# A change to a kernel

A Trainium2 kernel in raw Bass. Each change is traced through the code before it is run; then its result is given, and at the end why.

## The inputs

From the reference program:

~~~python
kernel_name = 'mk_adaln_ffn_d1_seqx_r4_30d875'
~~~

The reference program's inputs, by name, type and shape:

~~~text
x: float32 [2, 1024, 256]
cond_1024: float32 [2, 256]
L0_cond_weight: float32 [256, 256]
L0_ffn_router_w: float32 [8, 256]
L0_ffn_router_b: float32 [8]
L0_ffn_lang_w: float32 [4, 256]
L0_ffn_lang_b: float32 [4]
L0_ffn_w1: float32 [8, 256, 1024]
L0_ffn_b1: float32 [8, 1024]
L0_ffn_w2: float32 [8, 1024, 256]
L0_ffn_b2: float32 [8, 256]
~~~

## The kernel

This version passes the check below. Parts that the changes do not touch are left out, as marked.

~~~python
from contextlib import ExitStack
import concourse.bass as bass
from concourse import mybir
F32, F16, I32, U32 = mybir.dt.float32, mybir.dt.float16, mybir.dt.int32, mybir.dt.uint32
ALU, ACT, AX = mybir.AluOpType, mybir.ActivationFunctionType, mybir.AxisListType
RED = bass.bass_isa.ReduceOp
P = 128
NB, SEQ, D = 2, 1024, 256
E, L, F = 8, 4, 1024
NR = E + L
N = NB * SEQ
T = N // P
TB = T // NB
K = 2
NT = N * K // P + E - 1
KD, KF = D // P, F // P
GH = KF // 2
ROW = D + E
EPS = 1e-8
# ... lines 20 to 29 stand in the diff
C_GELU, C_H, C_O, C_P, NCUR = KF, KF + 1, KF + 2, KF + 3, KF + 4
def adaln_moe(nc, x, cond, cw, rw, rb, lw, lb, w1, b1, w2, b2, out):
    y_rows = nc.dram_tensor("y_rows", (N + P, ROW), F32, kind="Internal").ap()
    x_tiles = x.rearrange("b (t p) d -> p (b t) d", p=P)
    w1_v = w1.rearrange("e (k p) f -> e p k f", p=P)
    w2_v = w2.rearrange("e (c p) d -> e p c d", p=P)
    ctx = ExitStack()
    with ctx:
        def sb(name, shape, dt=F32):
            return ctx.enter_context(nc.sbuf_tensor(name, shape, dt))
        def sem(name):
            return ctx.enter_context(nc.semaphore(name))
        wsp = sb("wsp", [P, E, 4 * HALF], F16)
        stage = sb("stage", [P, SLOTS, HALF])
        pay = sb("pay", [P, T * ROW])
        onehot = sb("onehot", [P, K * T * P], F16)
        b2bc = sb("b2bc", [P, E, D])
        tilehot = sb("tilehot", [P, K * T, NT], F16)
        rows = sb("rows", [P, RING, ROW])
        scratch = wsp[:, E - 2, :].bitcast(F32)
        xin = wsp[:, E - 1, :].bitcast(F32).rearrange("p (t d) -> p t d", t=T)
# ... lines 51 to 55 left out
        W = carve(KD * D).rearrange("p (k d) -> p k d", k=KD)
        WT = carve(KD * D).rearrange("p (o i) -> p o i", o=KD)
# ... lines 58 to 60 left out
        ident = sb("ident", [P, P])
        tri = sb("tri", [P, P], F16)
        ones = sb("ones", [P, P], F16)
        iota = sb("iota", [P, P], I32)
        first = sb("first", [P, E], I32)
        home = sb("home", [P, E], I32)
        tok1 = sb("tok1", [P, T], I32)
        padi = sb("padi", [P, 1], I32)
        padf = sb("padf", [P, 1])
        tiles_i = sb("tiles_i", [1, NT - E, E], I32)
        te = sb("te", [1, NT], I32)
        condT = sb("condT", [P, KD, NB])
        ys = sb("ys", [P, KD, NB])
        ysq = sb("ysq", [P, KD, NB])
        RL = sb("RL", [NR, D])
        biasr = sb("biasr", [P, NR])
        R = sb("R", [P, KD, NR])
        Rd = sb("Rd", [P, NB, KD, NR])
        dv = sb("dv", [P, 5, KD * NB])
        dcol = sb("dcol", [P, KD, NB])
        b1r = sb("b1r", [E * KF, P])
        tab = sb("tab", [P, E, NCUR])
        cur = sb("cur", [P, RING, NCUR])
# ... lines 84 to 106 stand in the diff
        slot = sb("slot", [P, K, T])
        sloti = sb("sloti", [P, 3, K * T], I32)
        idx = sb("idx", [P, NT], U32)
        padv = sb("padv", [P, NT])
        warm = sb("warm", [P, 1])
# ... lines 112 to 122 left out
        eq, r2, oh = share(T, E), share(T, E), share(K, T, E)
        payv = pay[:, :].rearrange("p (t r) -> p t r", t=T)
        h32 = pay[:, 0:2 * GH * P].rearrange("p (g n) -> p g n", g=2)
        hsp = pay[:, 2 * GH * P:2 * GH * P + NH * GH * P].bitcast(F16).rearrange(
            "p (h s c n) -> p h s c n", h=NH, s=2, c=GH)
        ohv = onehot[:, :].rearrange("p (c s) -> p c s", s=P)
        xsp = onehot[:, 0:RING * 2 * D].rearrange("p (r s k n) -> p r s k n", r=RING, s=2, k=KD)
# ... lines 130 to 136 stand in the diff
        wt_psum = sem("wt_psum"); wt_ready = sem("wt_ready"); rb_psum = sem("rb_psum")
        sq_ready = sem("sq_ready"); v_psum = sem("v_psum"); v_ready = sem("v_ready"); v_root = sem("v_root")
        d_ready = sem("d_ready"); rd_ready = sem("rd_ready"); d_psum = sem("d_psum"); wr_psum = sem("wr_psum")
        wp_ready = sem("wp_ready"); b1_ready = sem("b1_ready"); b1_max = sem("b1_max")
        xt_psum = sem("xt_psum"); xt_ready = sem("xt_ready"); y_psum = sem("y_psum"); y_ready = sem("y_ready")
        y_sq = sem("y_sq"); ym_ready = sem("ym_ready"); y_max = sem("y_max")
        lang_in = sem("lang_in"); lang_exp = sem("lang_exp"); gap_in = sem("gap_in"); gap_exp = sem("gap_exp")
        picked = sem("picked"); p_ready = sem("p_ready"); ranked = sem("ranked"); hot_ready = sem("hot_ready")
        mapped = sem("mapped"); idx_ready = sem("idx_ready"); te_ready = sem("te_ready")
        w_sq = sem("w_sq"); w_max = sem("w_max"); w_scaled = sem("w_scaled"); w_hi = sem("w_hi"); w_split = sem("w_split")
        tab_ready = sem("tab_ready")
        dve_step = sem("dve_step")
# ... lines 149 to 189 stand in the diff
            g.memset(ident[:, :], 0.0).then_inc(consts, 1)
            g.memset(tri[:, :], 1.0).then_inc(consts, 1)
            g.memset(ones[:, :], 1.0).then_inc(consts, 1)
            g.iota(iota[:, :], pattern=[[1, P]], base=0, channel_multiplier=0).then_inc(consts, 1)
            g.iota(first[:, :], pattern=[[-1, E]], base=E, channel_multiplier=0).then_inc(consts, 1)
            g.iota(home[:, :], pattern=[[P, E]], base=0, channel_multiplier=0).then_inc(consts, 1)
            g.iota(tok1[:, :], pattern=[[P, T]], base=1, channel_multiplier=1).then_inc(consts, 1)
            g.iota(padi[:, :], pattern=[[0, 1]], base=N + 1, channel_multiplier=1).then_inc(consts, 1)
# ... lines 198 to 227 stand in the diff
                                     ).then_inc(gathered[j % RING], 16)
            pool.wait_ge(y_written, 16)
            pool.wait_ge(pads_out, 32)
            pool.wait_ge(idx_ready, 1)
            for j in range(RING):
# ... lines 233 to 241 stand in the diff
                g.indirect_dma_start(out=out, out_offset=bass.IndirectOffsetOnAxis(ap=idx[:, j:j + 1], axis=0),
                                     in_=outb[:, j % RING, :], in_offset=None,
                                     compute_op=ALU.add).then_inc(added, 16)
            pool.wait_ge(added, 16 * NT)
# ... lines 246 to 266 stand in the diff
                    last = mm(ps[:, 3, b * D + o * P:b * D + (o + 1) * P],
                              dcol[:, o, b:b + 1].broadcast_to([P, P]), ident[:, :], start=True, stop=True)
            last.then_inc(d_psum, 1)
            pe.wait_ge(rd_ready, 1)
            pe.wait_ge(wt_ready, 1)
            for b in range(NB):
                for k in range(KD):
                    for o in range(KD):
                        last = mm(ps[:, 4, (b * KD + k) * NR:(b * KD + k + 1) * NR], WT[:, o, k * P:(k + 1) * P],
                                  Rd[:, b, o, :], start=(o == 0), stop=(o == KD - 1))
            last.then_inc(wr_psum, 1)
            def transpose_x(t):
                if t % 4 == 0:
                    pe.wait_ge(x_in[t // 4], 16)
                if t >= 2:
                    pe.wait_ge(xt_ready, t - 1)
                for k in range(KD):
# ... lines 284 to 291 stand in the diff
                if t >= 2:
                    pe.wait_ge(y_ready, t - 1)
                for k in range(KD):
                    last = mm(ps[:, t % 2, 0:D + NR], xT[:, t % 2, k * P:(k + 1) * P], Wp[:, t // TB, k, :],
                              start=(k == 0), stop=(k == KD - 1))
                last.then_inc(y_psum, 1)
            pe.wait_ge(picked, 1)
            mm(ps[:, 2, 0:T * E], tri[:, :], M16[:, :, :].rearrange("p t e -> p (t e)"), start=True, stop=False)
            for t in range(T - 1):
                mm(ps[:, 2, (t + 1) * E:T * E].rearrange("p (a e) -> p a e", e=E), ones[:, :],
# ... lines 302 to 309 stand in the diff
                pe.wait_ge(gathered[u % RING], 16 * (i + 1 + u // RING))
                if not (isinstance(j, int) and j == 0):
                    pe.wait_ge(x_split, j)
# ... lines 313 to 383 stand in the diff
                    act.wait_ge(y_psum, t - 1)
                a.activation(xT[:, t % 2, :], ps[:, 5 + t % 2, 0:D], ACT.Copy).then_inc(xt_ready, 1)
                if t % 4 == 3:
                    c = t // 4
                    act.wait_ge(y_ready, t + 1)
# ... lines 389 to 422 stand in the diff
            steps = [0]
            def step(ins):
# ... lines 425 to 440 stand in the diff
            step(v.tensor_tensor(dv[:, 4, :], dv[:, 3, :], dv[:, 0, :], ALU.mult))
            step(v.tensor_scalar(dv[:, 3, :], dv[:, 4, :], -0.5, 1.5, ALU.mult, ALU.add))
            dve.wait_ge(v_ready, 1)
            v.tensor_tensor(dcol[:, :, :].rearrange("p o b -> p (o b)"), dv[:, 2, :], dv[:, 3, :],
                            ALU.mult).then_inc(d_ready, 1)
            dve.wait_ge(d_ready, 1)
            for b in range(NB):
                last = v.tensor_tensor(Rd[:, b, :, :], R[:, :, :], dcol[:, :, b:b + 1].broadcast_to([P, KD, NR]), ALU.mult)
            last.then_inc(rd_ready, 1)
            dve.wait_ge(d_psum, 1)
            for b in range(NB):
# ... lines 452 to 487 stand in the diff
            dve.wait_ge(y_ready, T)
            step(v.tensor_reduce(s1[:, 0, :], lang, AX.X, ALU.max))
            v.tensor_tensor(lpp[:, :, 0:L], lang, over(s1[:, 0, :], L), ALU.subtract).then_inc(lang_in, 1)
            dve.wait_ge(y_sq, 4)
            v.tensor_reduce(ysm[:, :], ysum[:, :], AX.X, ALU.max).then_inc(ym_ready, 1)
# ... lines 493 to 497 left out
            for q in range(E // L):
                last = v.scalar_tensor_tensor(out=route[:, :, q * L:(q + 1) * L], in0=le[:, :, :], scalar=0.1,
# ... lines 500 to 518 left out
            step(v.reciprocal(s1[:, 1, :], s1[:, 0, :]))
            step(v.tensor_tensor(s1[:, 2, :], s1[:, 5, :], s1[:, 1, :], ALU.mult))
            step(v.tensor_tensor(eq[:, :, :], oh[:, 0, :, :], over(s1[:, 1, :], E), ALU.mult))
            step(v.tensor_tensor(r2[:, :, :], oh[:, 1, :, :], over(s1[:, 2, :], E), ALU.mult))
            v.tensor_tensor(payv[:, :, D:ROW], eq[:, :, :], r2[:, :, :], ALU.add).then_inc(p_ready, 1)
# ... lines 524 to 547 stand in the diff
            for k in range(K):
# ... lines 549 to 590 stand in the diff
                dve.wait_ge(t_done, j + 1)
                if not (isinstance(j, int) and j < RING):
                    dve.wait_ge(o_ready, j - RING + 1)
                v.tensor_copy(cur[:, r, 0:C_P], tab[:, bass.ds(e, 1), 0:C_P].rearrange("p a c -> p (a c)"))
                v.tensor_copy(cur[:, r, C_P:NCUR], rows[:, r, bass.ds(e + D, 1)])
                v.tensor_scalar(xsp[:, r, 0, :, :].rearrange("p k n -> p (k n)"), ps[:, XB, 0:D], yscale[:, 0:1], None,
                                ALU.mult).then_inc(x_hi, 1)
                dve.wait_ge(x_hi, j + 1)
# ... lines 599 to 645 stand in the diff
        "L0_ffn_w1", "L0_ffn_b1", "L0_ffn_w2", "L0_ffn_b2"]
def kernel(**inputs):
    import numpy as _np
    import concourse.bacc as _bacc
# ... lines 650 to 661 left out
~~~

## The check

Each version is built for the chip and then run in the instruction-level simulator with its race detector on. The run must end, and the outputs must be finite and agree with the reference within bounds. A version can fail by a data race, a semaphore race, a deadlock, NaN or inf, wrong values, a read of memory that it has not written, or a refusal by the build. The simulator fills memory that was never written with NaN and refuses most reads of bytes that still belong to an earlier tile.

## Change 1, to the kernel above

~~~diff
--- before.py
+++ after.py
@@ -20,10 +20,15 @@
 HALF = KD * F
 SLOTS = 4
 RING = 3
+LAST = NT // RING - 1
+EARLY = 6
+PEELED = 2
 NH = 2 * RING
 BIG = 1e30
 FIELD_SCALE = 268 - 64
 FIELD_GELU = 27
+FIELD_MAX = 254
+ULP = float(1 << 23)
 FIELD_H = 389 - 128
 FIELD_HB = 267
 FIELD_O = 113 + 64
@@ -84,23 +89,23 @@
         wsum = sb("wsum", [P, 2 * E])
         wmax = sb("wmax", [P, 2 * E])
         wt = sb("wt", [P, 2 * E], I32)
-        wfield = sb("wfield", [P, 2 * E], I32)
         wscale = sb("wscale", [P, 2 * E])
         ysum = sb("ysum", [P, T // 4])
         ysm = sb("ysm", [P, 1])
         ymax = sb("ymax", [P, 1])
         yt = sb("yt", [P, 1], I32)
-        yfield = sb("yfield", [P, 1], I32)
         yscale = sb("yscale", [P, 1])
         bmx = sb("bmx", [P, E])
         bmax = sb("bmax", [P, E])
         bfield = sb("bfield", [P, E], I32)
-        fld = sb("fld", [P, 4, E])
-        fldi = sb("fldi", [P, 3, E], I32)
+        fld = sb("fld", [P, 2, E])
+        nfb = sb("nfb", [P, E])
+        yg = sb("yg", [P, 2])
         s1 = sb("s1", [P, 8, T])
         M16 = sb("M16", [P, T, E], F16)
         Mt = sb("Mt", [P, E], F16)
-        tl = sb("tl", [P, 6, E])
+        tl = sb("tl", [P, 4, L + E])
+        base = sb("base", [P, 3, E])
         tli = sb("tli", [P, 2, E], I32)
         cmp = sb("cmp", [1, NT - E, E])
         tef = sb("tef", [1, NT - E])
@@ -130,7 +135,7 @@
         outb = onehot[:, RING * 2 * D:RING * 4 * D].bitcast(F32).rearrange("p (r n) -> p r n", r=RING)
         ps = ctx.enter_context(nc.psum_tensor("ps", [P, 8, 512], F32))
         HB, OB, XB, MB = 0, 3, 6, 7
-        consts = sem("consts"); small_in = sem("small_in"); x_in = [sem(f"x_in{c}") for c in range(4)]
+        consts = sem("consts"); small_in = sem("small_in"); cond_in = sem("cond_in"); x_in = [sem(f"x_in{c}") for c in range(4)]
         w_in = [sem(f"w_in{i}") for i in range(SLOTS)]
         b2_in = sem("b2_in"); pads_out = sem("pads_out"); x_copied = sem("x_copied"); y_written = sem("y_written")
         zero_ready = sem("zero_ready")
@@ -149,41 +154,52 @@
         gathered = [sem(f"gathered{r}") for r in range(RING)]
         t_done = sem("t_done"); x_hi = sem("x_hi"); x_split = sem("x_split")
         l1_done = sem("l1_done"); gelu_done = sem("gelu_done"); h_hi = sem("h_hi"); h_split = sem("h_split")
-        l2_done = sem("l2_done"); o_read = sem("o_read"); o_ready = sem("o_ready"); added = sem("added")
+        l2_done = sem("l2_done"); o_sum = sem("o_sum"); o_read = sem("o_read"); o_ready = sem("o_ready"); added = sem("added")
+        def parts_of(n):
+            e = n // 2
+            if n % 2 == 0:
+                return [wsp[:, e, s * HALF:(s + 1) * HALF].rearrange("p (c d) -> p c d", d=D) for s in range(2)]
+            both = wsp[:, e, 2 * HALF:4 * HALF].rearrange("p (c s d) -> p c s d", c=KF, s=2)
+            return [both[:, :, s, :] for s in range(2)]
+        def staged(n):
+            return stage[:, n % SLOTS, :].rearrange("p (c d) -> p c d", d=D)
         def expert_of(eng, j):
+            if isinstance(j, int) and j < E:
+                return j
             return eng.value_load(te[0:1, bass.ds(j, 1)], min_val=0, max_val=E - 1)
         block = ctx.enter_context(nc.Block())
         @block.sync
         def _(sp):
-            sp.dma_start(W, cw.rearrange("(k p) d -> p k d", p=P)).then_inc(small_in, 16)
+            sp.dma_start(W, cw.rearrange("(k p) d -> p k d", p=P)).then_inc(cond_in, 16)
             for b in range(NB):
                 for k in range(KD):
                     sp.dma_start(condT[:, k, b:b + 1],
-                                 cond[b, k * P:(k + 1) * P].rearrange("(p a) -> p a", a=1)).then_inc(small_in, 16)
+                                 cond[b, k * P:(k + 1) * P].rearrange("(p a) -> p a", a=1)).then_inc(cond_in, 16)
             sp.dma_start(RL[0:E, :], rw).then_inc(small_in, 16)
             sp.dma_start(RL[E:NR, :], lw).then_inc(small_in, 16)
+            sp.dma_start(b1r[:, :], b1.rearrange("e (c p) -> (e c) p", p=P)).then_inc(small_in, 16)
             sp.dma_start(biasr[:, 0:E], rb.rearrange("(a n) -> a n", a=1).broadcast_to([P, E])).then_inc(small_in, 16)
             sp.dma_start(biasr[:, E:NR], lb.rearrange("(a n) -> a n", a=1).broadcast_to([P, L])).then_inc(small_in, 16)
-            sp.dma_start(b1r[:, :], b1.rearrange("e (c p) -> (e c) p", p=P)).then_inc(small_in, 16)
-            for c in range(4):
-                sp.dma_start(xin[:, 4 * c:4 * c + 4, :], x_tiles[:, 4 * c:4 * c + 4, :]).then_inc(x_in[c], 16)
-            for n in range(2 * E):
+            def load_weights(n):
                 if n >= SLOTS:
                     sp.wait_ge(w_split, n - SLOTS + 1)
                 src = (w1_v if n % 2 == 0 else w2_v)[n // 2]
                 dst = stage[:, n % SLOTS, :].rearrange("p (k f) -> p k f", k=KD if n % 2 == 0 else KF)
                 sp.dma_start(dst, src).then_inc(w_in[n % SLOTS], 16)
-                if n == 3:
+            for n in range(EARLY + SLOTS):
+                load_weights(n)
+                if n == 7:
                     sp.wait_ge(zero_ready, 1)
                     sp.dma_start(y_rows[N:N + P, :], rows[:, 0, :]).then_inc(pads_out, 16)
                     sp.dma_start(out[N:N + P, :], rows[:, 0, 0:D]).then_inc(pads_out, 16)
-                    sp.dma_start(out[0:N, :], x.rearrange("b s d -> (b s) d")).then_inc(x_copied, 16)
-                if n == 9:
-                    sp.wait_ge(p_ready, 1)
-                    sp.dma_start(y_rows[0:N, :].rearrange("(t p) r -> p t r", p=P), payv).then_inc(y_written, 16)
-                    sp.wait_ge(idx_ready, 1)
-                    sp.dma_start(b2bc[:, :, :].rearrange("p e d -> p (e d)"),
-                                 b2.rearrange("(a e) d -> a (e d)", a=1).broadcast_to([P, E * D])).then_inc(b2_in, 16)
+            sp.wait_ge(p_ready, 1)
+            sp.dma_start(y_rows[0:N, :].rearrange("(t p) r -> p t r", p=P), payv).then_inc(y_written, 16)
+            sp.dma_start(out[0:N, :], x.rearrange("b s d -> (b s) d")).then_inc(x_copied, 16)
+            sp.wait_ge(idx_ready, 1)
+            sp.dma_start(b2bc[:, :, :].rearrange("p e d -> p (e d)"),
+                         b2.rearrange("(a e) d -> a (e d)", a=1).broadcast_to([P, E * D])).then_inc(b2_in, 16)
+            for n in range(EARLY + SLOTS, 2 * E):
+                load_weights(n)
         @block.gpsimd
         def _(pool):
             g = nc.gpsimd
@@ -198,30 +214,32 @@
             g.iota(tiles_i[:, :, :], pattern=[[1, NT - E], [0, E]], base=0, channel_multiplier=0).then_inc(consts, 1)
             g.iota(te[:, 0:E], pattern=[[1, E]], base=0, channel_multiplier=0).then_inc(consts, 1)
             g.memset(lpp[:, :, L:L + 1], 0.0).then_inc(consts, 1)
+            g.memset(tl[:, :, 0:L], 0.0).then_inc(consts, 1)
             g.memset(rows[:, 0, :], 0.0).then_inc(zero_ready, 1)
-            pool.wait_ge(consts, 11)
+            pool.wait_ge(consts, 12)
             g.affine_select(out=ident[:, :], in_=ident[:, :], compare_op=ALU.not_equal, fill=1.0, base=0,
                             pattern=[[-1, P]], channel_multiplier=1).then_inc(consts, 1)
             g.affine_select(out=tri[:, :], in_=tri[:, :], compare_op=ALU.is_gt, fill=0.0, base=0,
                             pattern=[[1, P]], channel_multiplier=-1).then_inc(consts, 1)
             g.tensor_copy(padf[:, :], padi[:, :]).then_inc(consts, 1)
-            def split_hi(n):
-                e, o = n // 2, (n % 2) * 2 * HALF
+            def largest(n):
                 pool.wait_ge(w_sq, n + 1)
                 g.partition_all_reduce(wmax[:, n:n + 1], wsum[:, n:n + 1], P, RED.max).then_inc(w_max, 1)
-                if e == E - 2 and n % 2 == 0:
+            def split_hi(n):
+                if n + 1 < 2 * E:
+                    largest(n + 1)
+                if n == 2 * (E - 2):
                     pool.wait_ge(y_psum, T)
                 pool.wait_ge(w_scaled, n + 1)
-                g.tensor_scalar(wsp[:, e, o:o + HALF], stage[:, n % SLOTS, :], wscale[:, n:n + 1], 1.0,
+                g.tensor_scalar(parts_of(n)[0], staged(n), wscale[:, n:n + 1], 1.0,
                                 ALU.mult, ALU.mult).then_inc(w_hi, 1)
             pool.wait_ge(b1_ready, 1)
             g.partition_all_reduce(bmax[:, :], bmx[:, :], P, RED.max).then_inc(b1_max, 1)
-            for n in range(6):
+            largest(0)
+            for n in range(EARLY):
                 split_hi(n)
             pool.wait_ge(ym_ready, 1)
             g.partition_all_reduce(ymax[:, :], ysm[:, :], P, RED.max).then_inc(y_max, 1)
-            for n in range(6, 2 * E):
-                split_hi(n)
             def gather(j):
                 g.indirect_dma_start(out=rows[:, j % RING, :], out_offset=None, in_=y_rows,
                                      in_offset=bass.IndirectOffsetOnAxis(ap=idx[:, j:j + 1], axis=0)
@@ -233,9 +251,12 @@
                 gather(j)
             pool.wait_ge(x_copied, 16)
             for j in range(NT):
-                if j + RING < NT:
-                    pool.wait_ge(x_split, j + 1)
-                    gather(j + RING)
+                for n in range(EARLY + 2 * j, min(EARLY + 2 * j + 2, 2 * E)):
+                    split_hi(n)
+                for q in ([RING, RING + 1] if j == 0 else [j + RING + 1]):
+                    if q < NT:
+                        pool.wait_ge(x_split, q - RING + 1)
+                        gather(q)
                 pool.wait_ge(o_ready, j + 1)
                 if j:
                     pool.wait_ge(added, 16 * j)
@@ -246,21 +267,22 @@
         @block.tensor
         def _(pe):
             mm, tr = nc.tensor.matmul, nc.tensor.transpose
-            pe.wait_ge(consts, 14)
-            pe.wait_ge(small_in, 16 * 10)
+            pe.wait_ge(consts, 15)
+            pe.wait_ge(cond_in, 16 * 5)
             for o in range(KD):
                 for k in range(KD):
                     last = tr(ps[:, 0, (o * KD + k) * P:(o * KD + k + 1) * P], W[:, k, o * P:(o + 1) * P], ident[:, :])
             last.then_inc(wt_psum, 1)
-            for k in range(KD):
-                tr(ps[:, 1, k * NR:(k + 1) * NR], RL[:, k * P:(k + 1) * P], ident[0:NR, 0:NR])
-            tr(ps[:, 1, 64:64 + E * KF], b1r[:, :], ident[0:E * KF, 0:E * KF]).then_inc(rb_psum, 1)
             pe.wait_ge(sq_ready, 1)
             for o in range(KD):
                 for k in range(KD):
                     last = mm(ps[:, 2, o * NB:(o + 1) * NB], Wsq[:, k, o * P:(o + 1) * P], ysq[:, k, :],
                               start=(k == 0), stop=(k == KD - 1))
             last.then_inc(v_psum, 1)
+            pe.wait_ge(small_in, 16 * 5)
+            for k in range(KD):
+                tr(ps[:, 1, k * NR:(k + 1) * NR], RL[:, k * P:(k + 1) * P], ident[0:NR, 0:NR])
+            tr(ps[:, 1, 64:64 + E * KF], b1r[:, :], ident[0:E * KF, 0:E * KF]).then_inc(rb_psum, 1)
             pe.wait_ge(d_ready, 1)
             for b in range(NB):
                 for o in range(KD):
@@ -284,8 +306,9 @@
                     last = tr(ps[:, 5 + t % 2, k * P:(k + 1) * P], xin[:, t, k * P:(k + 1) * P], ident[:, :])
                 last.then_inc(xt_psum, 1)
             transpose_x(0)
-            pe.wait_ge(wp_ready, 1)
             for t in range(T):
+                if t % TB == 0:
+                    pe.wait_ge(wp_ready, t // TB + 1)
                 if t + 1 < T:
                     transpose_x(t + 1)
                 pe.wait_ge(xt_ready, t + 1)
@@ -302,8 +325,8 @@
                    M16[:, t:t + 1, :].broadcast_to([P, T - 1 - t, E]), start=False, stop=(t == T - 2))
             mm(ps[:, 3, 0:E], ones[:, :], Mt[:, :], start=True, stop=True).then_inc(ranked, 1)
             for c in range(K * T):
-                if c % T == 0:
-                    pe.wait_ge(hot_ready, c // T + 1)
+                if c == 0:
+                    pe.wait_ge(hot_ready, 1)
                 last = mm(ps[:, MB, 0:NT], ohv[:, c, :], tilehot[:, c, :], start=(c == 0), stop=(c == K * T - 1))
             last.then_inc(mapped, 1)
             def transpose_rows(j, i, u):
@@ -313,71 +336,80 @@
                 for k in range(KD):
                     last = tr(ps[:, XB, k * P:(k + 1) * P], rows[:, u % RING, k * P:(k + 1) * P], ident[:, :])
                 last.then_inc(t_done, 1)
-            def up(j, u):
-                e = expert_of(pe, j)
-                pe.wait_ge(w_split, 2 * e + 1)
-                pe.wait_ge(x_split, j + 1)
-                for gg in range(2):
-                    n = 2 * u + gg
-                    if not (isinstance(j, int) and 2 * j + gg < RING):
-                        pe.wait_ge(gelu_done, 2 * j + gg - 2)
-                    for c in range(GH):
-                        cc = gg * GH + c
-                        steps = [(w, s, k) for w, s in ((0, 0), (0, 1), (1, 0)) for k in range(KD)]
-                        for q, (w, s, k) in enumerate(steps):
-                            o = w * HALF + k * F + cc * P
-                            last = mm(ps[:, HB + n % RING, c * P:(c + 1) * P],
-                                      wsp[:, bass.ds(e, 1), o:o + P].rearrange("p a f -> p (a f)"),
-                                      xsp[:, u % RING, s, k, :], start=(q == 0), stop=(q == len(steps) - 1))
-                    last.then_inc(l1_done, 1)
-            def down(j, u):
-                e = expert_of(pe, j)
-                pe.wait_ge(w_split, 2 * e + 2)
-                if not (isinstance(j, int) and j < RING):
-                    pe.wait_ge(o_read, j - RING + 1)
-                for c in range(KF):
-                    if c % GH == 0:
-                        pe.wait_ge(h_split, 2 * j + c // GH + 1)
-                    for s, w in ((0, 0), (0, 1), (1, 0)):
-                        o = (2 + w) * HALF + c * D
-                        last = mm(ps[:, OB + u % RING, 0:D], hsp[:, (2 * u + c // GH) % NH, s, c % GH, :],
-                                  wsp[:, bass.ds(e, 1), o:o + D].rearrange("p a f -> p (a f)"),
-                                  start=(c == 0 and s == 0 and w == 0), stop=(c == KF - 1 and s == 1))
-                last.then_inc(l2_done, 1)
-            pe.wait_ge(te_ready, 1)
+            def blocks(uj, uu, ue, gg, dj, du, de, dg):
+                if uj is not None:
+                    if isinstance(uj, int) and uj < E:
+                        pe.wait_ge(w_split, 2 * uj + 1)
+                    pe.wait_ge(x_split, uj + 1)
+                    if not (isinstance(uj, int) and 2 * uj + gg < RING):
+                        pe.wait_ge(gelu_done, 2 * uj + gg - 2)
+                if dj is not None:
+                    if isinstance(dj, int) and dj < E:
+                        pe.wait_ge(w_split, 2 * dj + 2)
+                    if dg == 0 and not (isinstance(dj, int) and dj < RING):
+                        pe.wait_ge(o_read, dj - RING + 1)
+                    pe.wait_ge(h_split, 2 * dj + dg + 1)
+                up_last = down_last = None
+                for c in range(GH):
+                    if uj is not None:
+                        steps = [(0, 0, 0), (0, 0, 1), (0, 1, 0), (0, 1, 1), (1, 0, 0), (1, 1, 0)]
+                        for q, (w, k, s) in enumerate(steps):
+                            o = w * HALF + k * F + (gg * GH + c) * P
+                            up_last = mm(ps[:, HB + (2 * uu + gg) % RING, c * P:(c + 1) * P],
+                                         wsp[:, bass.ds(ue, 1), o:o + P].rearrange("p a f -> p (a f)"),
+                                         xsp[:, uu % RING, s, k, :], start=(q == 0), stop=(q == len(steps) - 1))
+                    if dj is not None:
+                        cc = dg * GH + c
+                        for s, width in ((0, 2 * D), (1, D)):
+                            o = 2 * HALF + cc * 2 * D
+                            down_last = mm(ps[:, OB + du % RING, 0:width], hsp[:, (2 * du + dg) % NH, s, c, :],
+                                           wsp[:, bass.ds(de, 1), o:o + width].rearrange("p a f -> p (a f)"),
+                                           start=(cc == 0 and s == 0), stop=(cc == KF - 1 and s == 1))
+                if uj is not None:
+                    up_last.then_inc(l1_done, 1)
+                if dj is not None and dg == 1:
+                    down_last.then_inc(l2_done, 1)
+            def turn(j, i, u, e_before, e_now, e_next, first=False, turned=True):
+                if turned:
+                    transpose_rows(j + 2, i, u + 2)
+                down = (None, 0, 0, 0) if first else (j - 1, u - 1 + RING, e_before, 1)
+                blocks(j + 1, u + 1, e_next, 0, *down)
+                blocks(j + 1, u + 1, e_next, 1, j, u, e_now, 0)
             transpose_rows(0, 0, 0)
             transpose_rows(1, 0, 1)
-            up(0, 0)
-            for u in range(RING):
-                transpose_rows(u + 2, 0, u + 2)
-                up(u + 1, u + 1)
-                down(u, u)
-            with pe.Fori(1, NT // RING - 1) as i:
+            for gg in range(2):
+                blocks(0, 0, 0, gg, None, 0, 0, 0)
+            for j in range(PEELED * RING):
+                turn(j, j // RING, j % RING, j - 1, j, j + 1, first=(j == 0))
+            pe.wait_ge(te_ready, 1)
+            pe.wait_ge(w_split, 2 * E)
+            with pe.Fori(PEELED, LAST) as i:
+                before, now = expert_of(pe, RING * i - 1), expert_of(pe, RING * i)
                 for u in range(RING):
-                    transpose_rows(RING * i + u + 2, i, u + 2)
-                    up(RING * i + u + 1, u + 1)
-                    down(RING * i + u, u)
-            i = NT // RING - 1
-            transpose_rows(NT - 1, i, 2)
-            up(NT - 2, 1)
-            down(NT - 3, 0)
-            up(NT - 1, 2)
-            down(NT - 2, 1)
-            down(NT - 1, 2)
+                    after = expert_of(pe, RING * i + u + 1)
+                    turn(RING * i + u, i, u, before, now, after)
+                    before, now = now, after
+            j = RING * LAST
+            es = [expert_of(pe, q) for q in range(j - 1, NT)]
+            turn(j, LAST, 0, es[0], es[1], es[2])
+            turn(j + 1, LAST, 1, es[1], es[2], es[3], turned=False)
+            blocks(None, 0, 0, 0, j + 1, 1, es[2], 1)
+            for dg in range(2):
+                blocks(None, 0, 0, 0, j + 2, 2, es[3], dg)
         @block.scalar
         def _(act):
             a = nc.scalar
+            for c in range(4):
+                act.dma_start(xin[:, 4 * c:4 * c + 4, :], x_tiles[:, 4 * c:4 * c + 4, :]).then_inc(x_in[c], 16)
             act.wait_ge(wt_psum, 1)
             a.activation(WT.rearrange("p o i -> p (o i)"), ps[:, 0, :], ACT.Copy).then_inc(wt_ready, 1)
             act.wait_ge(v_ready, 1)
             a.activation(dv[:, 1, :], dv[:, 0, :], ACT.Sqrt).then_inc(v_root, 1)
             def square_weights(n):
-                e, o = n // 2, (n % 2) * 2 * HALF + HALF
                 act.wait_ge(w_in[n % SLOTS], 16 * (n // SLOTS + 1))
-                if e >= E - 2:
+                if n // 2 >= E - 2:
                     act.wait_ge(y_psum, T)
-                a.activation(wsp[:, e, o:o + HALF], stage[:, n % SLOTS, :], ACT.Square,
-                             accum_out=wsum[:, n:n + 1]).then_inc(w_sq, 1)
+                a.activation(parts_of(n)[1], staged(n), ACT.Square, accum_out=wsum[:, n:n + 1]).then_inc(w_sq, 1)
             for t in range(T):
                 act.wait_ge(xt_psum, t + 1)
                 if t >= 2:
@@ -389,34 +421,35 @@
                     a.activation(ohv[:, 8 * c:8 * c + 8, :].rearrange("p (t b) s -> p t (b s)", b=2),
                                  payv[:, 4 * c:4 * c + 4, 0:D], ACT.Square,
                                  accum_out=ysum[:, c:c + 1]).then_inc(y_sq, 1)
-                if t in (2, 4, 6, 8, 10, 12):
-                    square_weights(t // 2 - 1)
+                if t % 2 == 1 and t >= 3:
+                    square_weights((t - 3) // 2)
             act.wait_ge(lang_in, 1)
             a.activation(le[:, :, :], lpp[:, :, 0:L], ACT.Exp).then_inc(lang_exp, 1)
-            for n in (6, 7):
-                square_weights(n)
             act.wait_ge(gap_in, 1)
             a.activation(s1[:, 5, :], s1[:, 4, :], ACT.Exp).then_inc(gap_exp, 1)
-            for n in range(8, 2 * E):
-                square_weights(n)
             a.activation(warm[:, :], s1[:, 4, 0:1], ACT.Gelu)
-            def gelus(j, u):
-                act.wait_ge(x_split, j + 1)
+            square_weights(7)
+            def gelus(j, u, gg):
+                n = 2 * u + gg
+                if gg == 0:
+                    act.wait_ge(x_split, j + 1)
+                act.wait_ge(l1_done, 2 * j + gg + 1)
+                if not (isinstance(j, int) and j == 0):
+                    act.wait_ge(h_split, 2 * j + gg - 1)
+                for c in range(GH):
+                    cc = gg * GH + c
+                    last = a.activation(h32[:, gg, c * P:(c + 1) * P], ps[:, HB + n % RING, c * P:(c + 1) * P],
+                                        ACT.Gelu, bias=cur[:, u, cc:cc + 1], scale=cur[:, u, C_GELU:C_GELU + 1])
+                last.then_inc(gelu_done, 1)
+            for j in range(PEELED * RING):
                 for gg in range(2):
-                    n = 2 * u + gg
-                    act.wait_ge(l1_done, 2 * j + gg + 1)
-                    if not (isinstance(j, int) and j == 0):
-                        act.wait_ge(h_split, 2 * j + gg - 1)
-                    for c in range(GH):
-                        cc = gg * GH + c
-                        last = a.activation(h32[:, gg, c * P:(c + 1) * P], ps[:, HB + n % RING, c * P:(c + 1) * P],
-                                            ACT.Gelu, bias=cur[:, u, cc:cc + 1], scale=cur[:, u, C_GELU:C_GELU + 1])
-                    last.then_inc(gelu_done, 1)
-            for u in range(RING):
-                gelus(u, u)
-            with act.Fori(1, NT // RING) as i:
+                    gelus(j, j % RING, gg)
+                    if 8 + 2 * j + gg < 2 * E:
+                        square_weights(8 + 2 * j + gg)
+            with act.Fori(PEELED, NT // RING) as i:
                 for u in range(RING):
-                    gelus(RING * i + u, u)
+                    for gg in range(2):
+                        gelus(RING * i + u, u, gg)
         @block.vector
         def _(dve):
             v = nc.vector
@@ -425,16 +458,16 @@
                 steps[0] += 1
                 ins.then_inc(dve_step, 1)
                 dve.wait_ge(dve_step, steps[0])
-            dve.wait_ge(small_in, 16 * 10)
+            dve.wait_ge(cond_in, 16 * 5)
             step(v.tensor_scalar(ys[:, :, :], condT[:, :, :], D ** -0.5, None, ALU.mult))
             step(v.tensor_tensor(ysq[:, :, :], ys[:, :, :], ys[:, :, :], ALU.mult))
             v.tensor_tensor(Wsq, W, W, ALU.mult).then_inc(sq_ready, 1)
+            dve.wait_ge(v_psum, 1)
+            v.tensor_scalar(dv[:, 0, :], ps[:, 2, 0:KD * NB], EPS, None, ALU.add).then_inc(v_ready, 1)
             dve.wait_ge(rb_psum, 1)
             step(v.tensor_copy(R[:, :, :], ps[:, 1, 0:KD * NR].rearrange("p (k n) -> p k n", k=KD)))
             step(v.tensor_copy(tab[:, :, 0:KF], ps[:, 1, 64:64 + E * KF].rearrange("p (e c) -> p e c", e=E)))
             v.tensor_reduce(bmx[:, :], tab[:, :, 0:KF], AX.X, ALU.max, apply_absolute_value=True).then_inc(b1_ready, 1)
-            dve.wait_ge(v_psum, 1)
-            v.tensor_scalar(dv[:, 0, :], ps[:, 2, 0:KD * NB], EPS, None, ALU.add).then_inc(v_ready, 1)
             dve.wait_ge(v_root, 1)
             step(v.reciprocal(dv[:, 2, :], dv[:, 1, :]))
             step(v.tensor_tensor(dv[:, 3, :], dv[:, 2, :], dv[:, 2, :], ALU.mult))
@@ -452,36 +485,32 @@
                 for k in range(KD):
                     v.scalar_tensor_tensor(out=Wp[:, b, k, 0:D], in0=W[:, k, :], scalar=ys[:, k, b:b + 1],
                                            in1=ps[:, 3, b * D:(b + 1) * D], op0=ALU.mult, op1=ALU.mult)
-            dve.wait_ge(wr_psum, 1)
-            for b in range(NB):
-                last = v.tensor_tensor(
+                if b == 0:
+                    dve.wait_ge(wr_psum, 1)
+                v.tensor_tensor(
                     Wp[:, b, :, D:D + NR],
                     ps[:, 4, b * KD * NR:(b + 1) * KD * NR].rearrange("p (k n) -> p k n", k=KD),
-                    ys[:, :, b:b + 1].broadcast_to([P, KD, NR]), ALU.mult)
-            last.then_inc(wp_ready, 1)
-            dve.wait_ge(b1_max, 1)
-            step(v.tensor_scalar(bfield[:, :], bmax[:, :].bitcast(I32), 23, None, ALU.logical_shift_right))
-            step(v.tensor_scalar(fld[:, 3, :], bfield[:, :], -1.0, float(FIELD_HB), ALU.mult, ALU.add))
+                    ys[:, :, b:b + 1].broadcast_to([P, KD, NR]), ALU.mult).then_inc(wp_ready, 1)
             def scale_weights(n):
                 dve.wait_ge(w_max, n + 1)
                 step(v.tensor_scalar(wt[:, n:n + 1], wmax[:, n:n + 1].bitcast(I32), 24, None, ALU.logical_shift_right))
-                step(v.tensor_scalar(wfield[:, n:n + 1], wt[:, n:n + 1], -1.0, float(FIELD_SCALE), ALU.mult, ALU.add))
-                v.tensor_scalar(wscale[:, n:n + 1].bitcast(I32), wfield[:, n:n + 1], 23, None,
-                                ALU.logical_shift_left).then_inc(w_scaled, 1)
+                v.tensor_scalar(wscale[:, n:n + 1].bitcast(I32), wt[:, n:n + 1], -ULP, FIELD_SCALE * ULP,
+                                ALU.mult, ALU.add).then_inc(w_scaled, 1)
             def split_lo(n):
-                e, o = n // 2, (n % 2) * 2 * HALF
+                if n + 1 < 2 * E:
+                    scale_weights(n + 1)
+                hi, lo = parts_of(n)
                 dve.wait_ge(w_hi, n + 1)
-                v.scalar_tensor_tensor(out=wsp[:, e, o + HALF:o + 2 * HALF], in0=stage[:, n % SLOTS, :],
-                                       scalar=wscale[:, n:n + 1], in1=wsp[:, e, o:o + HALF],
+                v.scalar_tensor_tensor(out=lo, in0=staged(n), scalar=wscale[:, n:n + 1], in1=hi,
                                        op0=ALU.mult, op1=ALU.subtract).then_inc(w_split, 1)
             for t in range(T):
                 dve.wait_ge(y_psum, t + 1)
                 v.tensor_tensor(lg[:, t, :], ps[:, t % 2, D:D + NR], biasr[:, :], ALU.add)
                 v.tensor_copy(payv[:, t, 0:D], ps[:, t % 2, 0:D]).then_inc(y_ready, 1)
-                if t in (4, 6, 8, 10, 12, 14):
-                    scale_weights(t // 2 - 2)
-                if t in (5, 7, 9, 11, 13, 15):
-                    split_lo((t - 1) // 2 - 2)
+                if t == 3:
+                    scale_weights(0)
+                if t % 2 == 1 and t >= 5:
+                    split_lo((t - 5) // 2)
             lang, route = lg[:, :, E:NR], lg[:, :, 0:E]
             def over(ap, n):
                 return ap.rearrange("p (t a) -> p t a", a=1).broadcast_to([P, T, n])
@@ -524,24 +553,18 @@
             dve.wait_ge(ranked, 1)
             step(v.tensor_scalar(tli[:, 0, :], ps[:, 3, 0:E], float(P - 1), None, ALU.add))
             step(v.tensor_scalar(tli[:, 1, :], tli[:, 0, :], 7, None, ALU.logical_shift_right))
-            step(v.tensor_scalar(tl[:, 0, :], tli[:, 1, :], -1.0, 0.0, ALU.add, ALU.max))
-            src = 0
-            for d in (1, 2, 4):
-                step(v.tensor_copy(tl[:, src + 1, 0:d], tl[:, src, 0:d]))
-                step(v.tensor_tensor(tl[:, src + 1, d:E], tl[:, src, d:E], tl[:, src, 0:E - d], ALU.add))
-                src += 1
-            step(v.tensor_tensor(cmp[:, :, :], tiles_i[:, :, :],
-                                 tl[0:1, src:src + 1, :].broadcast_to([1, NT - E, E]), ALU.is_ge))
-            step(v.tensor_reduce(tef[:, :], cmp[:, :, :], AX.X, ALU.add))
-            v.tensor_scalar(te[:, E:NT], tef[:, :], float(E - 1), None, ALU.min).then_inc(te_ready, 1)
-            step(v.tensor_tensor(tl[:, 4, :], tl[:, src, :], tl[:, 0, :], ALU.subtract))
-            step(v.tensor_scalar(tl[:, 5, :], tl[:, 4, :], float(P), float((E - 1) * P), ALU.mult, ALU.add))
-            step(v.tensor_tensor(tl[:, 1, :], tl[:, 5, :], home[:, :], ALU.subtract))
+            step(v.tensor_scalar(tl[:, 0, L:], tli[:, 1, :], -1.0, 0.0, ALU.add, ALU.max))
+            for q, d in enumerate((1, 2, 4)):
+                step(v.tensor_tensor(tl[:, q + 1, L:], tl[:, q, L:], tl[:, q, L - d:L + E - d], ALU.add))
+            ends = tl[:, 3, L:]
+            step(v.tensor_tensor(base[:, 0, :], ends, tl[:, 0, L:], ALU.subtract))
+            step(v.tensor_scalar(base[:, 1, :], base[:, 0, :], float(P), float((E - 1) * P), ALU.mult, ALU.add))
+            step(v.tensor_tensor(base[:, 2, :], base[:, 1, :], home[:, :], ALU.subtract))
             rank = ps[:, 2, 0:T * E].rearrange("p (t e) -> p t e", e=E)
             def each(ap):
                 return ap.rearrange("p (a e) -> p a e", a=1).broadcast_to([P, T, E])
             dve.wait_ge(p_ready, 1)
-            step(v.scalar_tensor_tensor(out=eq[:, :, :], in0=rank, scalar=float(P), in1=each(tl[:, 1, :]),
+            step(v.scalar_tensor_tensor(out=eq[:, :, :], in0=rank, scalar=float(P), in1=each(base[:, 2, :]),
                                         op0=ALU.is_ge, op1=ALU.mult))
             step(v.tensor_tensor(r2[:, :, :], rank, eq[:, :, :], ALU.add))
             step(v.tensor_tensor(eq[:, :, :], r2[:, :, :], each(home[:, :]), ALU.add))
@@ -549,42 +572,49 @@
                 step(v.tensor_tensor(r2[:, :, :], oh[:, k, :, :], eq[:, :, :], ALU.mult))
                 step(v.tensor_reduce(slot[:, k, :], r2[:, :, :], AX.X, ALU.add))
             step(v.tensor_copy(sloti[:, 0, :], slot[:, :, :].rearrange("p k t -> p (k t)")))
-            v.tensor_scalar(sloti[:, 1, :], sloti[:, 0, :], 7, None, ALU.logical_shift_right)
+            dve.wait_ge(y_max, 1)
             step(v.tensor_scalar(sloti[:, 2, :], sloti[:, 0, :], P - 1, None, ALU.bitwise_and))
-            dve.wait_ge(y_max, 1)
+            step(v.tensor_scalar(sloti[:, 1, :], sloti[:, 0, :], 7, None, ALU.logical_shift_right))
             for k in range(K):
-                def wide(ap, n):
-                    return ap.rearrange("p (t a) -> p t a", a=1).broadcast_to([P, T, n])
+                c = slice(k * T, (k + 1) * T)
+                v.tensor_tensor(ohv[:, c, :], iota[:, :].rearrange("p (a n) -> p a n", a=1).broadcast_to([P, T, P]),
+                                over(sloti[:, 2, c], P), ALU.is_equal)
+            for k in range(K):
                 c = slice(k * T, (k + 1) * T)
                 step(v.tensor_tensor(tilehot[:, c, :],
                                      iota[:, 0:NT].rearrange("p (a n) -> p a n", a=1).broadcast_to([P, T, NT]),
-                                     wide(sloti[:, 1, c], NT), ALU.is_equal))
-                v.tensor_tensor(tilehot[:, c, :], tilehot[:, c, :], wide(tok1[:, :], NT), ALU.mult)
-                v.tensor_tensor(ohv[:, c, :], iota[:, :].rearrange("p (a n) -> p a n", a=1).broadcast_to([P, T, P]),
-                                wide(sloti[:, 2, c], P), ALU.is_equal).then_inc(hot_ready, 1)
+                                     over(sloti[:, 1, c], NT), ALU.is_equal))
+            for k in range(K):
+                c = slice(k * T, (k + 1) * T)
+                last = v.tensor_tensor(tilehot[:, c, :], tilehot[:, c, :], over(tok1[:, :], NT), ALU.mult)
+            last.then_inc(hot_ready, 1)
+            step(v.tensor_scalar(yt[:, :], ymax[:, :].bitcast(I32), 24, None, ALU.logical_shift_right))
+            v.tensor_scalar(yscale[:, :].bitcast(I32), yt[:, :], -ULP, FIELD_SCALE * ULP, ALU.mult, ALU.add)
+            v.tensor_scalar(yg[:, 0:1], yt[:, :], -float(FIELD_GELU), None, ALU.add)
+            v.tensor_scalar(yg[:, 1:2], yt[:, :], -1.0, float(FIELD_H), ALU.mult, ALU.add)
+            dve.wait_ge(b1_max, 1)
+            step(v.tensor_scalar(bfield[:, :], bmax[:, :].bitcast(I32), 23, None, ALU.logical_shift_right))
+            step(v.tensor_scalar(nfb[:, :], bfield[:, :], -float(FIELD_HB), -float(FIELD_MAX), ALU.add, ALU.max))
+            wt2 = wt[:, :].rearrange("p (e w) -> p e w", w=2)
+            def tables(e0, e1):
+                dve.wait_ge(w_scaled, 2 * e1)
+                t1, t2 = wt2[:, e0:e1, 0], wt2[:, e0:e1, 1]
+                v.tensor_scalar(tab[:, e0:e1, C_GELU].bitcast(I32), t1, yg[:, 0:1], ULP, ALU.add, ALU.mult)
+                step(v.scalar_tensor_tensor(out=fld[:, 0, e0:e1], in0=t1, scalar=yg[:, 1:2], in1=nfb[:, e0:e1],
+                                            op0=ALU.subtract, op1=ALU.max))
+                v.tensor_scalar(tab[:, e0:e1, C_H].bitcast(I32), fld[:, 0, e0:e1], -ULP, None, ALU.mult)
+                step(v.scalar_tensor_tensor(out=fld[:, 1, e0:e1], in0=t2, scalar=float(FIELD_O), in1=fld[:, 0, e0:e1],
+                                            op0=ALU.add, op1=ALU.add))
+                step(v.tensor_scalar(tab[:, e0:e1, C_O].bitcast(I32), fld[:, 1, e0:e1], 1.0, ULP, ALU.max, ALU.mult))
+            tables(0, EARLY // 2)
             dve.wait_ge(mapped, 1)
             step(v.tensor_scalar(padv[:, :], ps[:, MB, 0:NT], 0.0, padf[:, 0:1], ALU.is_equal, ALU.mult))
             v.scalar_tensor_tensor(out=idx[:, :], in0=ps[:, MB, 0:NT], scalar=-1.0, in1=padv[:, :],
                                    op0=ALU.add, op1=ALU.add).then_inc(idx_ready, 1)
-            for n in range(6, 2 * E):
-                scale_weights(n)
-                split_lo(n)
-            step(v.tensor_scalar(yt[:, :], ymax[:, :].bitcast(I32), 24, None, ALU.logical_shift_right))
-            step(v.tensor_scalar(yfield[:, :], yt[:, :], -1.0, float(FIELD_SCALE), ALU.mult, ALU.add))
-            step(v.tensor_scalar(yscale[:, :].bitcast(I32), yfield[:, :], 23, None, ALU.logical_shift_left))
-            wt2 = wt[:, :].rearrange("p (e w) -> p e w", w=2)
-            ytb = yt[:, :].broadcast_to([P, E])
-            step(v.tensor_tensor(fld[:, 0, :], wt2[:, :, 0], ytb, ALU.add))
-            step(v.tensor_scalar(fld[:, 1, :], fld[:, 0, :], -1.0, float(FIELD_H), ALU.mult, ALU.add))
-            step(v.tensor_tensor(fld[:, 1, :], fld[:, 1, :], fld[:, 3, :], ALU.min))
-            step(v.tensor_scalar(fld[:, 1, :], fld[:, 1, :], 1.0, 254.0, ALU.max, ALU.min))
-            step(v.tensor_tensor(fld[:, 2, :], wt2[:, :, 1], fld[:, 1, :], ALU.subtract))
-            step(v.tensor_scalar(fld[:, 2, :], fld[:, 2, :], float(FIELD_O), None, ALU.add))
-            step(v.tensor_scalar(fld[:, 0, :], fld[:, 0, :], -float(FIELD_GELU), None, ALU.add))
-            step(v.tensor_scalar(fldi[:, :, :], fld[:, 0:3, :], 1.0, 254.0, ALU.max, ALU.min))
-            for q, c in ((0, C_GELU), (1, C_H), (2, C_O)):
-                last = v.tensor_scalar(tab[:, :, c].bitcast(I32), fldi[:, q, :], 23, None, ALU.logical_shift_left)
-            step(last)
+            step(v.tensor_tensor(cmp[:, :, :], tiles_i[:, :, :],
+                                 tl[0:1, 3:4, L:].broadcast_to([1, NT - E, E]), ALU.is_ge))
+            step(v.tensor_reduce(tef[:, :], cmp[:, :, :], AX.X, ALU.add))
+            v.tensor_scalar(te[:, E:NT], tef[:, :], float(E - 1), None, ALU.min).then_inc(te_ready, 1)
             def split_x(j, u):
                 e = expert_of(dve, j)
                 r = u % RING
@@ -599,47 +629,61 @@
                 v.scalar_tensor_tensor(out=xsp[:, r, 1, :, :].rearrange("p k n -> p (k n)"), in0=ps[:, XB, 0:D],
                                        scalar=yscale[:, 0:1], in1=xsp[:, r, 0, :, :].rearrange("p k n -> p (k n)"),
                                        op0=ALU.mult, op1=ALU.subtract).then_inc(x_split, 1)
-            def split_h(j, u):
-                for gg in range(2):
-                    n = (2 * u + gg) % NH
-                    hi, lo = (hsp[:, n, s, :, :].rearrange("p c n -> p (c n)") for s in range(2))
-                    s_h = cur[:, u % RING, C_H:C_H + 1]
-                    if gg == 0:
-                        dve.wait_ge(x_split, j + 1)
-                    dve.wait_ge(gelu_done, 2 * j + gg + 1)
-                    v.tensor_scalar(hi, h32[:, gg, :], s_h, None, ALU.mult).then_inc(h_hi, 1)
-                    dve.wait_ge(h_hi, 2 * j + gg + 1)
-                    v.scalar_tensor_tensor(out=lo, in0=h32[:, gg, :], scalar=s_h, in1=hi,
-                                           op0=ALU.mult, op1=ALU.subtract).then_inc(h_split, 1)
+            def split_h(j, u, gg):
+                n = (2 * u + gg) % NH
+                hi, lo = (hsp[:, n, s, :, :].rearrange("p c n -> p (c n)") for s in range(2))
+                s_h = cur[:, u % RING, C_H:C_H + 1]
+                if gg == 0:
+                    dve.wait_ge(x_split, j + 1)
+                dve.wait_ge(gelu_done, 2 * j + gg + 1)
+                v.tensor_scalar(hi, h32[:, gg, :], s_h, None, ALU.mult).then_inc(h_hi, 1)
+                dve.wait_ge(h_hi, 2 * j + gg + 1)
+                v.scalar_tensor_tensor(out=lo, in0=h32[:, gg, :], scalar=s_h, in1=hi,
+                                       op0=ALU.mult, op1=ALU.subtract).then_inc(h_split, 1)
             def rows_out(j, u):
                 e = expert_of(dve, j)
                 r = u % RING
+                s_o = cur[:, r, C_O:C_O + 1]
                 dve.wait_ge(l2_done, j + 1)
                 if not (isinstance(j, int) and j < RING):
                     dve.wait_ge(added, 16 * (j - RING + 1))
-                v.scalar_tensor_tensor(out=outb[:, r, :], in0=ps[:, OB + r, 0:D], scalar=cur[:, r, C_O:C_O + 1],
+                v.scalar_tensor_tensor(out=outb[:, r, :], in0=ps[:, OB + r, 0:D], scalar=s_o,
                                        in1=b2bc[:, bass.ds(e, 1), :].rearrange("p a d -> p (a d)"),
+                                       op0=ALU.mult, op1=ALU.add).then_inc(o_sum, 1)
+                dve.wait_ge(o_sum, j + 1)
+                v.scalar_tensor_tensor(out=outb[:, r, :], in0=ps[:, OB + r, D:2 * D], scalar=s_o, in1=outb[:, r, :],
                                        op0=ALU.mult, op1=ALU.add).then_inc(o_read, 1)
                 dve.wait_ge(o_read, j + 1)
                 v.tensor_scalar(outb[:, r, :], outb[:, r, :], cur[:, r, C_P:NCUR], None, ALU.mult).then_inc(o_ready, 1)
+            def turn(j, u, first=False, turned=True, split=()):
+                split = list(split)
+                if turned:
+                    split_x(j + 2, u + 2)
+                split_h(j, u, 1)
+                for n in split[:1]:
+                    split_lo(n)
+                if not first:
+                    rows_out(j - 1, u - 1 + RING)
+                split_h(j + 1, u + 1, 0)
+                for n in split[1:]:
+                    split_lo(n)
+                if split:
+                    tables(split[0] // 2, split[0] // 2 + 1)
             dve.wait_ge(y_written, 16)
             dve.wait_ge(b2_in, 16)
+            dve.wait_ge(te_ready, 1)
             split_x(0, 0)
             split_x(1, 1)
-            split_h(0, 0)
-            for u in range(RING):
-                split_x(u + 2, u + 2)
-                split_h(u + 1, u + 1)
-                rows_out(u, u)
-            with dve.Fori(1, NT // RING - 1) as i:
+            split_h(0, 0, 0)
+            for j in range(PEELED * RING):
+                turn(j, j % RING, first=(j == 0),
+                     split=range(EARLY + 2 * j, min(EARLY + 2 * j + 2, 2 * E)))
+            with dve.Fori(PEELED, LAST) as i:
                 for u in range(RING):
-                    split_x(RING * i + u + 2, u + 2)
-                    split_h(RING * i + u + 1, u + 1)
-                    rows_out(RING * i + u, u)
-            split_x(NT - 1, 2)
-            split_h(NT - 2, 1)
-            rows_out(NT - 3, 0)
-            split_h(NT - 1, 2)
+                    turn(RING * i + u, u)
+            turn(NT - 3, 0)
+            turn(NT - 2, 1, turned=False)
+            split_h(NT - 1, 2, 1)
             rows_out(NT - 2, 1)
             rows_out(NT - 1, 2)
 _INS = ["x", "cond_1024", "L0_cond_weight", "L0_ffn_router_w", "L0_ffn_router_b", "L0_ffn_lang_w", "L0_ffn_lang_b",
~~~

### Trace

1. Hunks in order.
 - Constants: LAST=12, EARLY=6, PEELED=2, ULP, FIELD_MAX.
 - Tensors: `wfield`, `yfield` and `fldi` go. `nfb`, `yg`, `base` and a padded `tl` arrive.
 - Semaphores: `cond_in`, `o_sum`.
 - Helpers: `parts_of` interleaves the hi and lo parts of w2, and `expert_of` returns an int for j<8.
 - sync: weight loads, pads, the `out` copy and b2 are reordered.
 - gpsimd: the `tl` memset (consts 12 and 15), `largest(n+1)` inside `split_hi`, and the last ten `split_hi` moved into the scatter loop.
 - tensor: reordered setup, `wp_ready` per batch, and `blocks`/`turn` with 512-wide down products in banks 3 to 5.
 - scalar: x loads, and squares spread between gelus.
 - vector: fused exponent arithmetic, the prefix sum, `tables`, `split_h` by half, a two-part `rows_out`, and `turn` with interleaved `split_lo`.

2. Constants. Before `pool.wait_ge(consts, 12)` there are 8 increments in the first group, then `tiles_i`, `te`, `lpp` and `tl`, which makes 12. Three more give the 15 that PE waits for. DVE reads the `tl` pad long after `v_psum`, which PE raises after consts 15, so the pad is written first. For d=4 the slice `L - d:L + E - d` is 0:8, inside the 12 columns.

3. Input semaphores. `cond_in` gets 1+4 DMAs, waited at 16*5. `small_in` gets RL twice, b1r and biasr twice, again 5. Each wait asks for the full total. The biasr reader on DVE comes after `rb_psum`, which PE raises only after `small_in`.

4. Exponents. `wt` times -ULP plus 204*ULP is a multiple of 2^23 with a small factor, so fp32 holds it exactly. C_H is -max(t1+yt-FIELD_H, nfb), which equals the old min, and nfb caps it at 254. C_O is t2+FIELD_O+fld0, as before. `yg` and `nfb` are written before the two steps that precede `tables`. Values agree for ordinary magnitudes.

5. Down product. For s=0 the moving slice at `2 * HALF + cc * 2 * D`, width 512, is hi then lo of chunk cc. For s=1 only hi is used. One start, at cc=0 and s=0, covers all 512 fp32 columns, exactly one bank. `rows_out` adds the two halves with the bias taken once. The second add reads `outb` after `o_sum`, and PE reuses the bank after `o_read`, raised by that second add.

6. Do the early weights stall in the t loop? Square n runs on ACT at t=2n+3, and `split_lo(n)` on DVE at t=2n+5.
 - At t=5, `split_lo(0)` calls `scale_weights(1)`, needing w_max 2. `largest(1)` stands inside `split_hi(0)` and needs w_sq 2, which is square 1 at ACT t=5.
 - ACT's `y_ready` waits at t=7, 11 and 15 are met before DVE's split in the same t.
 - At t=15, `split_lo(5)` needs w_max 7, from w_sq 7, square 6. Load 6 needs w_split 3, already there.
 The loop drains with w_max=7, w_hi=6, w_scaled=7, w_split=6.

7. sync after that: load 9 needs w_split 6, present. The `p_ready` and `idx_ready` waits then depend on DVE work before its main loop, which step 6 lets DVE reach. `te_ready` is raised by DVE itself before its own wait.

8. Pool main loop, j=0. `split_hi(6)` calls `largest(7)`, which needs w_sq 8. Square 7 is issued on ACT before the gelus, and load 7 needed w_split 4. It then needs w_scaled 7, present, and raises w_hi to 7. `split_hi(7)` calls `largest(8)`, needing w_sq 9, square 8 after `gelus(0, 0, 0)`. w_max reaches 9, w_hi 8. Gathers 3 and 4 wait for x_split 1 and 2. Then comes `pool.wait_ge(o_ready, j + 1)`, which is o_ready 1.

9. DVE `turn(0, 0, first=True, ...)`: `split_x(2)`, `split_h(0,0,1)`, `split_lo(6)` needing w_max 8 and w_hi 7, no `rows_out`, `split_h(1,1,0)` needing gelu_done 3, then `split_lo(7)` needing w_max 9 and w_hi 8. PE reaches l1_done 3 with `blocks(1, 1, 1, 0, ...)` from w_split 3 and x_split 2, so ACT supplies gelu_done 3. `tables(3, 4)` needs w_scaled 8, set in `split_lo(6)`. Turn 0 completes, and o_ready is still 0.

10. DVE `turn(1, 1, split=range(8, 10))`. Who raises o_ready 1, and when? `split_x(3)` and `split_h(1,1,1)` come first. Next is `for n in split[:1]: split_lo(n)`, n=8. Its first act is `scale_weights(n + 1)`, that is `dve.wait_ge(w_max, 10)`. Only after it stands `rows_out(j - 1, ...)`, `rows_out(0)`, the sole source of o_ready 1.

11. Which instruction raises w_max to 10? The calls are `largest(0)` and one per `split_hi(n)`: after n=0..7 the count is 9. The tenth is `largest(9)`, the opening of `split_hi(8)`, and `range(EARLY + 2 * j, ...)` places n=8 in Pool iteration j=1. Iteration 1 lies behind iteration 0's wait for o_ready 1. `bmax` and `ymax` reductions raise `b1_max` and `y_max`, so no other increment helps. Even without the scale wait, `dve.wait_ge(w_hi, 9)` depends on the same `split_hi(8)`.

12. Can program order on either engine be sidestepped? Both waits are sequencer waits in their engine's own stream. The Trainium skill describes each engine as having its own instruction stream and program counter, meeting the others only through semaphores. DVE waits for Pool and Pool waits for DVE: a closed cycle. ACT and PE merely run dry.

13. Remaining places. The `tables` for expert 3+j end in turn j, before `split_x(j+3)` in turn j+1. The last tiles, es for 35 to 38, match `blocks` for 36, 37 and 38. `h32` overlays `pay`, but the `y_written` wait precedes `split_x`, and gelus wait for `x_split`. No earlier fault appears in these.

14. Weighing: the cycle of steps 8 to 11 depends on no timing. Pool holds at o_ready 1 with `split_hi(8)` unissued, while DVE holds at w_max 10 with `rows_out(0)` unissued. It is met at the second tile, before any result leaves, and setup shows no prior race or bad read. The forecast is a deadlock.

Verdict before the run: it deadlocks (chance of passing: 4 in 100).

### Result

The version deadlocked.

~~~text
DeadlockException: Deadlock detected!
simulate(): machine quiescent with 21 timeline(s) still parked — deadlock:
  core 0 I-180: parked on SemWait { wait: SyncWait { sync_type: semaphore, id: 168, ant_name: Some("o_ready"), wait_mode: sem_ge_imm, wait_value: Some(1), wait_reg: None }, receive_overhead_ns: 8 }
  core 0 I-3226: parked on SemWait { wait: SyncWait { sync_type: semaphore, id: 107, ant_name: Some("w_in0"), wait_mode: sem_ge_imm, wait_value: Some(64), wait_reg: None }, receive_overhead_ns: 4 }
  core 0 I-3677: parked on SemWait { wait: SyncWait { sync_type: semaphore, id: 168, ant_name: Some("o_ready"), wait_mode: sem_ge_imm, wait_value: Some(1), wait_reg: None }, receive_overhead_ns: 7 }
  core 0 I-91: parked on SemWait { wait: SyncWait { sync_type: semaphore, id: 152, ant_name: Some("w_split"), wait_mode: sem_ge_imm, wait_value: Some(9), wait_reg: None }, receive_overhead_ns: 0 }
[cut]
~~~

## Trying a fix

The message, which is cut, shows two waits for `o_ready` 1. One fits Pool's scatter 0. The other cannot be the trace's `w_max` 10 wait. It fits `split_x(3)` on DVE, whose printed guard waits for `o_ready` at `j - RING + 1`, which is 1. Only `rows_out(0)` raises it, and the new DVE `turn` puts `rows_out(j - 1)` after `split_x(j + 2)`, in turn 1 too. The old order finished tile 0 first. `w_split` 9 and `w_in0` 64 follow: load 12 needs `split_lo(8)`, and square 12 needs load 12. The guard is needed, since `cur` row 0 still serves tile 0. Steps 10 and 11 give a second cycle through `split_lo(8)`. A repair must place `rows_out(j - 1)` before both; the head of `turn` does so in every turn.

~~~diff
--- before.py
+++ after.py
@@ -658,4 +658,6 @@
             def turn(j, u, first=False, turned=True, split=()):
                 split = list(split)
+                if not first:
+                    rows_out(j - 1, u - 1 + RING)
                 if turned:
                     split_x(j + 2, u + 2)
@@ -663,6 +665,4 @@
                 for n in split[:1]:
                     split_lo(n)
-                if not first:
-                    rows_out(j - 1, u - 1 + RING)
                 split_h(j + 1, u + 1, 0)
                 for n in split[1:]:
~~~

`rows_out(j - 1)` needs `l2_done` j, from the first `blocks` call of PE's turn j. That call asks for `x_split` j+2, `gelu_done` 2j and `h_split` 2j, all available after DVE's turn j-1. Then `o_ready` j frees both `split_x(j + 2)` and Pool's next weight splits. The `added` wait looks back at older scatters only, and no count changes. The remaining risk is a fault in later tiles or in values that the deadlock hid, so passing is likely but not certain. Chance of passing: 85 in 100.

The patched version passed the check.

The patched version passed. That confirms that the hoisted `rows_out` ends both waits and uncovers no third fault; it was not run on a chip. The patch cures the fault and keeps the delayed turn. Giving up the split of tile j+2's rows ahead of tile j-1's output is no loss, since the guard in `split_x(j + 2)` needs `o_ready` j in every turn from 1 on. The patch only gives up the freedom to run `split_h(j, u, 1)` ahead of that output. "A repair must place `rows_out(j - 1)` before both" is too strong: for `split_lo(8)`, moving Pool's `split_hi(8)` ahead of its `o_ready` 1 wait is another place.

## Why change 1 failed

The rule is from the code: a wait cannot be met by a later instruction of its own stream. Before the change, `rows_out(u, u)` ran in one trip and `split_x` of the tile three later ran in the next, so the guard in `split_x` looked back at work already issued.

The second cycle has its own rule: two streams must not each hold, behind a wait, the increment that the other waits for. Before the change, both engines did all their weight splits ahead of their tile loops, so none stood behind `o_ready`.

A chip would hang too (not run), since each engine's stream is sequential.

The trace in hindsight. The outcome was reached by a wrong first cause. The trace found a real second cycle, but Vector never gets that far. Step 10 passed over `split_x(3)` with "`split_x(3)` and `split_h(1,1,1)` come first", though `split_x(3)` holds `dve.wait_ge(o_ready, j - RING + 1)`.

False: step 12, "DVE waits for Pool and Pool waits for DVE"; Vector waits for its own `rows_out(0)`. Step 13, "No earlier fault appears in these"; `split_x(3)` is earlier. Step 14, "DVE holds at w_max 10"; it holds at `o_ready` 1.

Step 4 has a small slip that decides nothing: `nfb` is not written before the two steps that precede `tables`; the second of those steps writes it. Steps 8 and 11 recount correctly: `w_max` stands at 9. The patched version has neither cycle. None of the deciding steps used left-out lines.

To carry over. When a change delays a producing call by one loop turn, list every wait inside the helpers called before it in that turn and check that none needs its increment. Then check the other engine's work queued behind the same wait.
